# A change to a kernel

A Trainium2 kernel in raw Bass for eight cores. Each change is traced through the code before it is run; then its result is given, and at the end why.

## The inputs

From the reference program:

~~~python
kernel_name = 'mk_hybrid_d1_jaxref_r8_827d92'
~~~

The reference program's inputs, by name, type and shape, before any split over the cores:

~~~text
L0_attn_a_x: float32 [2, 1024, 128]
L0_attn_a_Wq: float32 [128, 128]
L0_attn_a_bq: float32 [128]
L0_attn_a_Wkd: float32 [128, 64]
L0_attn_a_bkd: float32 [64]
L0_attn_a_Wku: float32 [32, 256]
L0_attn_a_bku: float32 [256]
L0_attn_a_Wo: float32 [128, 128]
L0_attn_a_bo: float32 [128]
L0_attn_b_W_q: float32 [128, 128]
L0_attn_b_W_k: float32 [128, 128]
L0_attn_b_W_v: float32 [128, 128]
L0_attn_b_W_o: float32 [128, 128]
L0_attn_b_W_down_kv: float32 [128, 32]
L0_attn_b_W_up_k: float32 [32, 128]
L0_attn_b_W_up_v: float32 [32, 128]
L0_ffn_gate_w: float32 [64, 128]
L0_ffn_gate_bias: float32 [64]
L0_ffn_eg_w: float32 [64, 64, 128]
L0_ffn_eu_w: float32 [64, 64, 128]
L0_ffn_ed_w: float32 [64, 128, 64]
L0_ffn_sg_w: float32 [128, 128]
L0_ffn_su_w: float32 [128, 128]
L0_ffn_sd_w: float32 [128, 128]
~~~

## The kernel

This version passes the check below. Parts that the changes do not touch are left out, as marked.

~~~python
from contextlib import ExitStack
import concourse.bass as bass
from concourse import mybir
F32 = mybir.dt.float32
BF16 = mybir.dt.bfloat16
F16 = mybir.dt.float16
ALU = mybir.AluOpType
ACT = mybir.ActivationFunctionType
AX = mybir.AxisListType
U32 = mybir.dt.uint32
P = 128
B, T, C, H = 2, 1024, 128, 16
D = C // H
CORES = 8
KT = T // P
OWN = B * KT // CORES
PAIRS_OF_TILES = KT // OWN
HG = 4
NG = H // HG
BANK = 512
E, I, TOPK, GROUPS, TOPG = 64, 64, 6, 8, 4
PAIRS = E // 2
LAT = 32
EPS = 1e-5
XS, WS, HS = 16.0, 256.0, 16.0
QS = 16.0
TERMS = 3
LS = 4.0
LROWS = TERMS * LAT
DECAY = 0.01
BELOW = -1e30
ROWS1, PITCH1 = TERMS * D, 32
# ... lines 33 to 39 stand in the diff
    def __init__(self, nc, whole, scope, label, like=None):
        self.nc, self.whole, self.scope, self.label = nc, whole, scope, label
        self.sems, self.like = {}, like.sems if like else {}
    def sem(self, *names):
        for n in names:
            if n not in self.sems:
                self.sems[n] = self.like[n] if n in self.like else \
                    self.whole.enter_context(self.nc.semaphore(f"{n}_{self.label}"))
        made = [self.sems[n] for n in names]
        return made if len(made) > 1 else made[0]
    def sb(self, name, shape, dt):
        return self.scope.enter_context(self.nc.sbuf_tensor(f"{name}_{self.label}", shape, dt))
def clear_semaphores(sp, phases):
    numbers = sorted({s.num for ph in phases for s in ph.sems.values()})
    first = numbers[0]
    for n, after in zip(numbers, numbers[1:] + [None]):
        if after != n + 1:
            sp.sem_clear(range(first, n + 1))
            first = after
def kernel_program(nc, ins, spread, out):
    with ExitStack() as whole:
        def keep(s, shape, dt):
            return whole.enter_context(nc.sbuf_tensor(s, shape, dt))
        ps = whole.enter_context(nc.psum_tensor("ps", [P, 8 * BANK], F32))
        def bank(i, n=1):
            return ps[:, i * BANK:(i + n) * BANK]
        phases = {}
        def phase(label, scope, like=None):
            phases[label] = Phase(nc, whole, scope, label, phases.get(like))
            return phases[label]
        row = lambda a: a.rearrange("(o n) -> o n", o=1)
        first = {"ident": (ins["ident"], [P, P], F32), "factors": (ins["factors"], [P, 16], F32),
                 "wq": (ins["wq"], [P, NG, P], F32), "qk_bias": (ins["qk_bias"], [P, 4 * NG], F32),
                 "wkd": (ins["wkd"], [P, 2, LROWS], F32), "bkd": (ins["bkd"], [LROWS, 2], F32),
                 "wku": (ins["wku"], [LROWS, NG * P + C], F32),
                 "bv": (row(ins["bv"]).broadcast_to([P, C]), [P, C], F32)}
        later = {"ident_h": (ins["ident_h"], [P, P], F16),
                 "causal": (ins["causal"], [P, BANK], F32),
# ... lines 78 to 84 stand in the diff
                  "k_decay": (ins["k_decay"], [LROWS, 2, KPOS2 * P], F32),
                  "q_decay": (ins["q_decay"], [P, OWN * P], F32), "diagonal": (ins["diagonal"], [P, 7 * P], F32)}
        w = {key: keep(f"w_{key}", shape, dt) for group in (first, later) for key, (_, shape, dt) in group.items()}
        x_tok = keep("x_tok", [P, KT, C], F32)
        v_group = keep("v_group", [P, KT, NG, HG, 32], F32)
        wh = keep("wh", [P, PAIRS + 1, 3 * P], F16)
        wl = keep("wl", [P, PAIRS + 1, 3 * P], F16)
        first_loaded, later_loaded, second_loaded = (
            whole.enter_context(nc.semaphore(s)) for s in ("first_loaded", "later_loaded", "second_loaded"))
        attn_first = keep("attn_tok", [P, KT, NG, HG, D], F32)
        with ExitStack() as layer:
            def lb(s, shape, dt):
                return layer.enter_context(nc.sbuf_tensor(s, shape, dt))
            q_stack = lb("q_stack", [P, NG, HG, T], F16)
            k_stack = lb("k_stack", [P, NG, T], F16)
            with ExitStack() as scope:
                x_first = scope.enter_context(nc.sbuf_tensor("x_first", [P, KT, C], F32))
                xnT = scope.enter_context(nc.sbuf_tensor("xnT_1", [P, T], F32))
                q_flat = scope.enter_context(nc.sbuf_tensor("q_flat", [P, NG, T], F16))
                with ExitStack() as norm:
                    norm_phase(nc, phase("norm1", norm), x_first, KT, w, xnT, bank,
                               start=(ins["x"], ins["x_own_order"], x_tok, v_group, first_loaded,
                                      [(w[k], first[k][0]) for k in first], later_loaded,
                                      [(w[k], later[k][0]) for k in later]))
                project_first(nc, phase("project1", scope), w, xnT, v_group, q_flat, q_stack, k_stack, bank)
            with ExitStack() as scope:
                attention_phase(nc, phase("attention1", scope), CausalScores(w, q_stack, k_stack), w, v_group,
                                attn_first, bank, later=(later_loaded, len(later)),
                                aside=(ins["experts"], wh, wl, x_tok))
        w |= {key: keep(f"w_{key}", shape, dt) for key, (_, shape, dt) in second.items()}
        with ExitStack() as layer:
            xh, xl = (layer.enter_context(nc.sbuf_tensor(s, [P, T], F16)) for s in ("xh", "xl"))
            score = layer.enter_context(nc.sbuf_tensor("score", [P, KT, E], F32))
            with ExitStack() as scope:
                xnT = scope.enter_context(nc.sbuf_tensor("xnT_2", [P, T], F32))
# ... lines 120 to 126 stand in the diff
            def lb(s, shape, dt):
                return layer.enter_context(nc.sbuf_tensor(s, shape, dt))
            q_stack = lb("q_stack2", [P, STACKS2, PER2, OWN * P], F16)
            k_stack = lb("k_stack2", [P, STACKS2, KPOS2 * P], F16)
# ... lines 131 to 137 stand in the diff
                project_second(nc, phase("project2", scope, "project1"), w, xnT, v_group, q_flat, q_stack, keys, bank)
            with ExitStack() as scope:
                attention_phase(nc, phase("attention2", scope, "attention1"), DecayedScores(w, q_stack, k_stack), w, v_group,
                                attn_tok, bank, keys=keys)
            xh, xl = (lb(s, [P, OWN * P], F16) for s in ("xh2", "xl2"))
            score = lb("score2", [P, OWN, E], F32)
            with ExitStack() as scope:
                xnT = scope.enter_context(nc.sbuf_tensor("xnT_4", [P, OWN * P], F32))
# ... lines 146 to 152 stand in the diff
    width = per * P
    chunks = tiles // per
    ident = w["ident"]
    stats = ph.sb("stats", [P, tiles, 6], F32)
    mv = ph.sb("mv", [P, tiles, 2], F32)
    ve = ph.sb("ve", [P, 4, tiles], F32)
    xn = ph.sb("xn", [P, tiles, C], F32)
    if attention:
        attnT = ph.sb("attnT", [P, tiles * P], F32)
    (attn_turned, attn_ready, out_ps, added, stat_ready, var_ready, preset, rstd_ready, shift_ready, turned,
     xnT_ready, high_ready, logits_ps) = ph.sem(
        "attn_turned", "attn_ready", "out_ps", "added", "stat_ready", "var_ready", "preset", "rstd_ready",
        "shift_ready", "turned", "xnT_ready", "high_ready", "logits_ps")
    xn_ready = [ph.sem(f"xn_ready{k}") for k in range(chunks)]
    by_dve = range(1 if chunks > 1 else 0, chunks)
    if start:
        x_loaded = [ph.sem(f"x_loaded{k}") for k in range(chunks)]
    def some(k):
# ... lines 171 to 173 left out
    def chunk(k):
        return slice(k * width, (k + 1) * width)
    def columns(t):
        return slice(t % per * P, (t % per + 1) * P)
    with nc.Block() as block:
        if start:
            x_in, x_own_order, x_tok, v_group, first_loaded, first, later_loaded, later = start
            @block.sync
            def _(sp):
                x_tiles = x_in.rearrange("(t p) c -> p t c", p=P)
                for k in range(chunks):
                    sp.dma_start(x[:, part(k), :], x_tiles[:, part(k), :]).then_inc(x_loaded[k], 16)
                for dst, src in first:
                    sp.dma_start(dst.ap(), src).then_inc(first_loaded, 16)
                for dst, src in later:
                    sp.dma_start(dst.ap(), src).then_inc(later_loaded, 16)
                sp.dma_start(x_tok[:, :, :], x_own_order.rearrange("(t p) c -> p t c", p=P)).then_inc(later_loaded, 16)
        @block.vector
        def _(dve):
            def statistics(k):
                if attention:
                    dve.wait_ge(out_ps, k + 1)
                    rows = x[:, part(k), :].rearrange("p t c -> p (t c)")
                    nc.vector.tensor_tensor(rows, rows, bank(2 + k % 2)[:, 0:width], ALU.add).then_inc(added, 1)
                    dve.wait_ge(added, k + 1)
# ... lines 199 to 206 left out
                nc.vector.tensor_scalar(ve[:, 0, part(k)], mv[:, part(k), 1], EPS, None, ALU.add).then_inc(var_ready, 1)
            def normalise(k):
# ... lines 209 to 212 left out
                if k in by_dve:
                    dve.wait_ge(shift_ready, k + 1)
                    for t in some(k):
                        nc.vector.tensor_scalar(xn[:, t, :], x[:, t, :], ve[:, 2, t:t + 1], ve[:, 3, t:t + 1],
                                                ALU.mult, ALU.add).then_inc(xn_ready[k], 1)
# ... lines 218 to 240 left out
        def _(pe):
# ... lines 242 to 264 left out
            for t in range(tiles):
                pe.wait_ge(xn_ready[t // per], t % per + 1)
                nc.tensor.transpose(bank(4 + t // per)[:, columns(t)], xn[:, t, :], ident[:, :]).then_inc(turned, 1)
# ... lines 268 to 272 left out
        def _(act):
            if attention:
                for k in range(chunks):
                    act.wait_ge(attn_turned, k + 1)
                    nc.scalar.activation(attnT[:, chunk(k)], bank(k % 2)[:, 0:width], ACT.Copy).then_inc(attn_ready, 1)
# ... lines 278 to 285 left out
            for k in range(chunks):
                act.wait_ge(turned, per * (k + 1))
                nc.scalar.activation(xnT[:, chunk(k)], bank(4 + k)[:, 0:width], ACT.Copy).then_inc(xnT_ready, 1)
# ... lines 289 to 299 left out
def project_first(nc, ph, w, xnT, v_group, q_flat, q_stack, k_stack, bank):
    chunks = T // BANK
    per = BANK // P
# ... lines 303 to 310 left out
    RING = 4
    taken = ph.sb("high_of_low_rows", [P, RING, BANK], F16)
    (scaled, weight_high, weight_split, gelu_ps, gelu_ready, lat_ready, lat_taken, lat_split, qk_ps, taken_ready,
     stacked, v_ps, placed, cleared) = ph.sem(
# ... lines 315 to 318 left out
    def chunk(k):
        return slice(k * BANK, (k + 1) * BANK)
    with nc.Block() as block:
# ... lines 322 to 325 left out
        def _(sp):
            sp.wait_ge(cleared, 1)
            for g in range(NG):
                sp.wait_ge(stacked, (g + 1) * chunks)
                for h in range(HG):
                    rows = slice(PITCH1 * h, PITCH1 * (h + 1))
                    sp.dma_start(q_stack[rows, g, h, :], q_flat[rows, g, :]).then_inc(placed, 16)
            sp.wait_ge(placed, 16 * NG * HG)
        @block.tensor
        def _(pe):
# ... lines 336 to 339 left out
            pe.wait_ge(scaled, 2)
            for j, (o, g, k) in enumerate(jobs):
                if j >= RING:
                    pe.wait_ge(stacked, j - RING + 1)
# ... lines 344 to 358 left out
        def _(act):
# ... lines 360 to 366 left out
            act.wait_ge(scaled, 2)
            for j, (o, g, k) in enumerate(jobs):
# ... lines 369 to 373 left out
                if j >= RING:
                    act.wait_ge(stacked, j - RING + 1)
# ... lines 376 to 380 left out
        def _(dve):
            nc.vector.tensor_scalar(wq[:, :, :], w["wq"][:, :, :], QS, None, ALU.mult).then_inc(scaled, 1)
            nc.vector.tensor_scalar(bias[:, :], w["qk_bias"][:, :], QS, None, ALU.mult).then_inc(scaled, 1)
            dve.wait_ge(scaled, 2)
            dve.wait_ge(weight_high, 1)
            nc.vector.scalar_tensor_tensor(out=wku[:, :], in0=w["wku"][:, :], scalar=LS, in1=wku_high[:, :],
                                           op0=ALU.mult, op1=ALU.subtract).then_inc(weight_split, 1)
            for j, (o, g, k) in enumerate(jobs):
# ... lines 389 to 399 left out
                nc.vector.scalar_tensor_tensor(
                    out=stacks[o][:, g, chunk(k)], in0=bank(4 + j % RING),
                    scalar=bias[:, 2 * o * NG + g:2 * o * NG + g + 1], in1=taken[:, j % RING, :],
                    op0=ALU.add, op1=ALU.subtract).then_inc(stacked, 1)
# ... lines 404 to 410 left out
def project_second(nc, ph, w, xnT, v_group, q_flat, q_stack, keys, bank):
    chunks = T // BANK
    per = BANK // P
# ... lines 414 to 425 left out
    RING, TAKEN = 6, 3
    taken = ph.sb("k_high_of_low_rows", [P, TAKEN, BANK], F16)
    (kv_ps, kv_ready, lat_ps, raw_ready, plain_taken, plain_split, weight_high, weight_split, q_ps, value_ready,
     q_taken_ready, q_stacked, k_ps, k_taken_ready, k_stacked, v_ps, placed, cleared) = ph.sem(
# ... lines 430 to 432 left out
    side_ready, side_taken, side_split = ([ph.sem(f"{n}{c}") for c in range(len(pieces))]
# ... lines 434 to 437 left out
    def chunk(k):
        return slice(k * BANK, (k + 1) * BANK)
# ... lines 440 to 444 left out
    with nc.Block() as block:
        @block.sync
        def _(sp):
            sp.wait_ge(cleared, 1)
            sp.wait_ge(q_stacked, STACKS2)
            for h in range(PER2):
                rows = slice(PITCH2 * h, PITCH2 * (h + 1))
                sp.dma_start(q_stack[rows, :, h, :], q_flat[rows, :, :]).then_inc(placed, 16)
            sp.wait_ge(placed, 16 * PER2)
        @block.tensor
        def _(pe):
# ... lines 456 to 460 left out
            for k in range(chunks):
                nc.tensor.matmul(bank(k), w["b_wk"][:, :], xnT[:, chunk(k)], start=True, stop=False)
                nc.tensor.matmul(bank(k), w["b_wv"][:, :], xnT[:, chunk(k)], start=False, stop=True).then_inc(kv_ps, 1)
# ... lines 464 to 483 left out
        def _(act):
# ... lines 485 to 496 left out
            for k in range(chunks):
                act.wait_ge(kv_ps, k + 1)
                nc.scalar.activation(kv[:, chunk(k)], bank(k), ACT.Copy).then_inc(kv_ready, 1)
# ... lines 500 to 502 left out
                nc.scalar.activation(raw[:, chunk(k)], bank(k)[0:LROWS, :], ACT.Copy, scale=LS).then_inc(raw_ready, 1)
# ... lines 504 to 507 left out
            nc.scalar.activation(plain_high[:, :], raw[:, :], ACT.Copy, scale=low(LROWS, MSIDE)).then_inc(plain_taken, 1)
# ... lines 509 to 518 left out
        def _(dve):
            dve.wait_ge(weight_high, 1)
            nc.vector.scalar_tensor_tensor(out=wu[:, :, :], in0=w["b_wu"][:, :, :], scalar=LS, in1=wu_high[:, :, :],
                                           op0=ALU.mult, op1=ALU.subtract).then_inc(weight_split, 1)
            def query(s):
# ... lines 524 to 526 left out
                nc.vector.tensor_tensor(value[:, s % VALUES, :], bank(QB + s % VALUES)[:, 0:own], w["q_decay"][:, :],
                                        ALU.mult).then_inc(value_ready, 1)
            def decay(c):
# ... lines 530 to 532 left out
                nc.vector.tensor_tensor(sides[:, :, piece(c)],
                                        latents.rearrange("p (o n) -> p o n", o=1).broadcast_to([LROWS, 2, n]),
                                        w["k_decay"][:, :, piece(c)], ALU.mult).then_inc(side_ready[c], 1)
            def split(c):
                dve.wait_ge(side_taken[c], 1)
                nc.vector.tensor_tensor(sides3[:, :, piece(c)], sides[:, :, piece(c)], side_high[:, :, piece(c)],
                                        ALU.subtract).then_inc(side_split[c], 1)
# ... lines 540 to 555 left out
            for j, (s, c) in enumerate(jobs):
                dve.wait_ge(k_taken_ready, j + 1)
                nc.vector.tensor_tensor(k_stack[:, s, piece(c)], key_bank(j), taken[:, j % TAKEN, 0:pieces[c][1]],
                                        ALU.subtract).then_inc(k_stacked, 1)
# ... lines 560 to 565 left out
        def _(pool):
            def query(s):
                pool.wait_ge(q_taken_ready, s + 1)
                nc.gpsimd.tensor_tensor(q_flat[:, s, :], value[:, s % VALUES, :], q_taken[:, s % VALUES, :],
                                        ALU.subtract).then_inc(q_stacked, 1)
# ... lines 571 to 574 left out
            nc.gpsimd.tensor_tensor(plain3[:, :], raw[:, :], plain_high[:, :], ALU.subtract).then_inc(plain_split, 1)
            for s in range(2 * chunks, STACKS2):
                query(s)
class DecayedKeys:
    TAKEN = 3
# ... lines 580 to 595 left out
class CausalScores:
# ... lines 597 to 607 left out
    def units(self):
        half = KT // 2
        units = []
# ... lines 611 to 627 left out
class DecayedScores:
# ... lines 629 to 641 left out
    def units(self):
        units = []
# ... lines 644 to 653 left out
    def banks(self):
        own = OWN * P
        before = [(0, 0, 0, own, 0, 0, False), (1, 1, P, own, 0, 0, False)]
        after = [(KT, 0, 0, P, P, P, True), (KT + 1, 1, 0, own, own, own + P, True)]
        whole = [(j, j, 0, own) for j in range(OWN, KT)]
        def at(j, col):
# ... lines 660 to 662 left out
def attention_phase(nc, ph, scores, w, v_group, attn_tok, bank, later=None, aside=None, keys=None):
    ident = w["ident"]
    units, steps = scores.units(), scores.banks()
    QT = scores.query_tiles
    Q = QT * P
    NU, NS = len(units), len(steps)
# ... lines 669 to 683 left out
    if aside:
        experts, wh, wl, x_tok = aside
# ... lines 686 to 697 left out
    key_taken_ready = ph.sem("key_taken_ready")
    (slot_full, slot_free, st_full, exp_done, pv_done, o_ready, max_ready, inverse_ready, preset,
     raw_high, raw_times, raw_low, selected) = ph.sem(
        "slot_full", "slot_free", "st_full", "exp_done", "pv_done", "o_ready", "max_ready",
        "inverse_ready", "preset", "raw_high", "raw_times", "raw_low", "selected")
    moved = [ph.sem(f"moved_by_{e}") for e in ("dve", "pool")]
    max_loaded = [ph.sem(f"max_loaded{g}") for g in range(NG)]
    raw_loaded = [ph.sem(f"raw_loaded{b}") for b in range(2)]
# ... lines 706 to 735 left out
    passed, turn, turned = 0, None, 0
# ... lines 737 to 766 left out
    with nc.Block() as block:
        @block.sync
        def _(sp):
            if aside:
                def load(b):
                    if b >= 2:
                        sp.wait_ge(raw_low, b - 1)
# ... lines 774 to 777 left out
            for g in range(NG):
                sp.wait_ge(slot_free, number["MT", g, 0, 0] + 1)
                for h in range(HG):
                    sp.dma_start(scores.max_row(g, h), max_neg[h * QT:(h + 1) * QT, g, :]).then_inc(max_loaded[g], 16)
# ... lines 782 to 786 left out
        def _(pe):
            if later:
                pe.wait_ge(later[0], 16 * (later[1] + 1))
            for kind, g, a, b in order:
                if kind in ("S", "K", "MT", "ON"):
                    n = number[kind, g, a, b]
                    at = slot_bank(n)
                    if slots_before(n) > 0:
                        pe.wait_ge(slot_free, slots_before(n))
                if kind == "K":
                    s, c = keys.jobs(g)[a]
                    keys.product(at[:, 0:keys.pieces[c][1]], s, c).then_inc(slot_full, 1)
# ... lines 799 to 805 left out
                elif kind == "MT":
                    pe.wait_ge(max_ready, g + 1)
                    nc.tensor.transpose(at[0:MR, 0:P], row_max[:, :], ident[:, :]).then_inc(slot_full, 1)
# ... lines 809 to 841 left out
        def _(act):
# ... lines 843 to 856 left out
            for g in range(NG):
                for s in range(NS):
                    n = g * NS + s
                    width = sum(q1 - q0 for _, _, q0, q1, _, _, _ in steps[s])
# ... lines 861 to 872 left out
                    if aside and 0 <= b < BATCHES:
# ... lines 874 to 877 left out
                        else:
                            act.wait_ge(raw_times, b + 1)
                            nc.scalar.activation(next(halves_of(b)), raw[:, b % 2, :], ACT.Copy).then_inc(raw_high, 1)
# ... lines 881 to 885 left out
        def own_order(pool, g):
# ... lines 887 to 898 left out
            for j in range(1, n):
                nc.gpsimd.tensor_tensor(pair(attn_tok, g, j), kept(g, n - 1 + j), kept(g, 2 * n - 2 + j), ALU.add)
                nc.gpsimd.tensor_tensor(kept(g, j) if j < n - 1 else pair(attn_tok, g, 0), kept(g, j - 1), kept(g, j),
                                        ALU.add).then_inc(moved[1], 1)
                pool.wait_ge(moved[1], n * g + 1 + j)
        @block.vector
        def _(dve):
# ... lines 906 to 909 left out
            turns = 0
# ... lines 911 to 926 left out
            for n, (kind, g, a, b) in enumerate(slots):
                at = slot_bank(n)
                dve.wait_ge(slot_full, n + 1)
                if kind == "S":
                    h, places, width, table = units[a][1]
# ... lines 932 to 949 left out
                elif kind == "K":
# ... lines 951 to 954 left out
                    nc.vector.tensor_tensor(keys.k_stack[:, s, keys.piece(c)], at[:, 0:size],
                                            key_taken[:, job % keys.TAKEN, 0:size], ALU.subtract).then_inc(slot_free, 1)
# ... lines 957 to 959 left out
                else:
# ... lines 961 to 963 left out
                    dve.wait_ge(inverse_ready, turns)
                    nc.vector.tensor_tensor(
                        attn[:, a * o_tiles:(a + 1) * o_tiles, g, :, :], view[:, :, :, 0:D],
                        inverse[:, g, a, :, :].rearrange("p k (h o) -> p k h o", o=1).broadcast_to([P, o_tiles, HG, D]),
                        ALU.mult).then_inc(slot_free, 1)
# ... lines 969 to 972 left out
        def _(pool):
# ... lines 974 to 980 left out
            def split(b):
                high, low = halves_of(b)
                pool.wait_ge(raw_high, b + 1)
                nc.gpsimd.tensor_tensor(low, raw[:, b % 2, :], high, ALU.subtract).then_inc(raw_low, 1)
            def order_group(g):
                pool.wait_ge(slot_free, number["ON", g, O_BANKS - 1, 0] + 1)
                own_order(pool, g)
            if aside:
                pool.wait_ge(later[0], 16 * (later[1] + 1))
                nc.gpsimd.tensor_tensor(x_tok[:, :, :], x_tok[:, :, :],
                                        w["bo"][:, :].rearrange("p (o c) -> p o c", o=1).broadcast_to([P, KT, C]),
                                        ALU.add)
            for n in range(NG * NS):
                select(n)
                if aside:
                    if n % NS == LAG + 1 and n > NS:
                        order_group(n // NS - 1)
                    if n >= 3 and n % 2 and (n - 3) // 2 < BATCHES:
                        split((n - 3) // 2)
def split_product(nc, dst, high_w, low_w, high, low, first, last):
# ... lines 1001 to 1007 stand in the diff
    tokens = tiles * P
    SG, SE = 8 - TOPG, 8 - TOPK
    BIG = 1e30
    ident, ident_h = w["ident"], w["ident_h"]
    best = ph.sb("best", [P, tiles, GROUPS + SG], F32)
    best_left = ph.sb("best_left", [P, tiles, GROUPS + SG], F32)
    chosen = ph.sb("chosen", [P, tiles, GROUPS], F32)
    masked = ph.sb("masked", [P, tiles, E + SE], F32)
# ... lines 1016 to 1027 stand in the diff
    hh = ph.sb("hh", [P, RING, width], F16)
    hl = ph.sb("hl", [P, RING, width], F16)
# ... lines 1030 to 1052 stand in the diff
            if over:
                clear_semaphores(sp, over)
            if loads:
# ... lines 1056 to 1071 stand in the diff
                rows = out.rearrange("(t p) c -> p t c", p=P)
                for k in range(chunks):
                    sp.wait_ge(added, k + 1)
                    sp.dma_start(rows[:, per * k:per * (k + 1), :], x_tok[:, per * k:per * (k + 1), :])\
                        .then_inc(stored, 16)
                sp.wait_ge(stored, 16 * chunks)
        @block.tensor
        def _(pe):
            def product(dst, p, m, high, low, first, last):
                cols = slice(m * P, (m + 1) * P)
                return split_product(nc, dst, wh[:, p, cols], wl[:, p, cols], high, low, first, last)
            def down(u):
                p, k = units[u]
# ... lines 1085 to 1113 stand in the diff
                if u >= 2:
                    pe.wait_ge(silu_done, u - 1)
                product(bank(GATE + u % 2)[:, 0:width], p, 0, xh[:, chunk(k)], xl[:, chunk(k)], True, True)\
                    .then_inc(gate_ps, 1)
                if u >= 2:
                    pe.wait_ge(gated_done, u - 1)
                product(bank(UP + u % 2)[:, 0:width], p, 1, xh[:, chunk(k)], xl[:, chunk(k)], True, True)\
# ... lines 1121 to 1127 stand in the diff
                if u >= LAG:
# ... lines 1129 to 1134 stand in the diff
        @block.scalar
        def _(act):
            def high(u):
                act.wait_ge(hidden_done, u + 1)
                if u >= RING:
# ... lines 1140 to 1151 stand in the diff
                    .then_inc(y_ready, 1)
            for u, (p, k) in enumerate(units):
                act.wait_ge(gate_ps, u + 1)
                if u >= RING:
                    act.wait_ge(gated_done, u - RING + 1)
                nc.scalar.activation(act_g[:, u % RING, :], bank(GATE + u % 2)[:, 0:width], ACT.Silu,
                                     scale=1.0 / (XS * WS)).then_inc(silu_done, 1)
                if u == 2:
                    copy_weights(0)
                if u >= 1:
                    high(u - 1)
                if u % UNITS == TURN and k + 1 < chunks:
                    copy_weights(k + 1)
                if u % UNITS == LAG and k:
                    copy_sums(k - 1)
            high(NU - 1)
            copy_sums(chunks - 1)
        @block.vector
        def _(dve):
            links = 0
            def link(ins_):
                nonlocal links
                links += 1
                ins_.then_inc(step, 1)
                dve.wait_ge(step, links)
            def route(k):
                some = slice(per * k, per * (k + 1))
                in_chunk = range(per * k, per * (k + 1))
                link(nc.vector.tensor_tensor(
# ... lines 1181 to 1192 left out
                link(last)
                yield
                link(nc.vector.tensor_tensor(chosen[:, some, :], best_left[:, some, 0:GROUPS], best[:, some, 0:GROUPS],
                                             ALU.not_equal))
                for g in range(GROUPS):
                    e = E // GROUPS
                    last = nc.vector.tensor_tensor(
                        masked[:, some, g * e:(g + 1) * e], score[:, some, g * e:(g + 1) * e],
                        chosen[:, some, g:g + 1].broadcast_to([P, per, e]), ALU.mult)
                link(last)
                yield
                for t in in_chunk:
                    last = nc.vector.max(top[:, 1, t, :], masked[:, t, :])
                link(last)
                yield
                for t in in_chunk:
                    last = nc.vector.match_replace(left[:, t, :], top[:, 1, t, :], masked[:, t, :], -BIG)
                link(last)
                yield
                link(nc.vector.tensor_tensor(score[:, some, :], left[:, some, 0:E], masked[:, some, 0:E], ALU.not_equal))
                yield
                link(nc.vector.tensor_tensor(score[:, some, :], score[:, some, :], masked[:, some, 0:E], ALU.mult))
                yield
                link(nc.vector.tensor_reduce(total[:, 0, some], score[:, some, :], AX.X, ALU.add))
                link(nc.vector.tensor_scalar(total[:, 1, some], total[:, 0, some], 1e-8, None, ALU.add))
                link(nc.vector.reciprocal(total[:, 0, some], total[:, 1, some]))
                link(nc.vector.tensor_scalar(total[:, 1, some], total[:, 0, some], HS, None, ALU.mult))
                yield
# ... lines 1221 to 1231 stand in the diff
                nc.vector.scalar_tensor_tensor(out=gated[:, u % RING, :], in0=bank(UP + u % 2)[:, 0:width],
                                               scalar=HS / (XS * WS), in1=act_g[:, u % RING, :], op0=ALU.mult,
                                               op1=ALU.mult).then_inc(gated_done, 1)
                dve.wait_ge(gated_done, u + 1)
                if u >= RING:
                    dve.wait_ge(low_done, u - RING + 1)
                nc.vector.tensor_copy(hidden[:, u % RING, :], gated[:, u % RING, :]).then_inc(hidden_done, 1)
            def weighted(u):
                dve.wait_ge(up_ps, u + 1)
                dve.wait_ge(silu_done, u + 1)
                nc.vector.scalar_tensor_tensor(out=gated[:, u % RING, :], in0=bank(UP + u % 2)[:, 0:width],
# ... lines 1243 to 1263 stand in the diff
            for u, (p, k) in enumerate(units):
                if u and p == PAIRS:
                    shared(u)
                elif u:
                    weighted(u)
                if u == 3 and k + 1 < chunks:
                    steps = route(k + 1)
                if 3 <= u < UNITS and k + 1 < chunks:
                    next(steps, None)
                if u % UNITS == OUTPUT + 1 and k:
                    add_sums(k - 1)
            add_sums(chunks - 1)
        @block.gpsimd
        def _(pool):
            nc.gpsimd.memset(best[:, :, GROUPS:], BIG).then_inc(filled, 1)
            nc.gpsimd.memset(masked[:, :, E:], BIG).then_inc(filled, 1)
            for u in range(NU):
                pool.wait_ge(high_done, u + 1)
                if u >= RING:
                    pool.wait_ge(down_done, u - RING + 1)
                nc.gpsimd.tensor_tensor(hl[:, u % RING, :], hidden[:, u % RING, :], hh[:, u % RING, :], ALU.subtract)\
                    .then_inc(low_done, 1)
def kernel(**inputs):
    import numpy as np
    import concourse.bacc as bacc
    from concourse.bass_utils import run_bass_kernel_spmd
    def get(n):
        return np.asarray(inputs[n])
    def in_rows(a, heads, pitch, copies):
        a = a.reshape(a.shape[:-1] + (H // heads, heads, 1, D))
        a = np.concatenate([a] * copies, -2).reshape(a.shape[:-2] + (copies * D,))
        a = np.concatenate([a, np.zeros(a.shape[:-1] + (pitch - copies * D,), np.float32)], -1)
        return a.reshape(a.shape[:-3] + (H // heads, heads * pitch))
    def low_rows(kept, heads, pitch, copies):
        one = np.zeros((heads, pitch), np.float32)
# ... lines 1299 to 1305 left out
    shared["wkd"] = np.stack([np.concatenate([wkd[:, half]] * TERMS, 1) for half in (slice(LAT), slice(LAT, None))], 1)
# ... lines 1307 to 1311 left out
    def bias_rows(b, kept, top):
        rows = in_rows(b, HG, PITCH1, TERMS)
        rows.reshape(NG, HG, PITCH1)[:, :, ROWS1] = top
        low = np.where(low_rows(kept, HG, PITCH1, TERMS) > 0, rows, np.zeros_like(rows))
        return [rows, low]
    shared["qk_bias"] = np.concatenate(bias_rows(get("L0_attn_a_bq"), 1, 0.0) + bias_rows(bku[:C], 2, QS)).T
# ... lines 1318 to 1320 left out
    shared["b_wd"] = np.concatenate([get("L0_attn_b_W_down_kv")] * TERMS, 1)
    def one_side(side):
        rows = in_rows(get("L0_attn_b_W_up_k"), PER2, PITCH2 // 2, TERMS).reshape(LAT, STACKS2, PER2, PITCH2 // 2)
        pad = np.zeros((LAT, STACKS2, PER2, PITCH2), np.float32)
        pad[..., side * TERMS * D:(side + 1) * TERMS * D] = rows[..., :TERMS * D]
        return np.concatenate([pad.reshape(LAT, -1), get("L0_attn_b_W_up_v")], 1)
    shared["b_wu"] = np.concatenate([np.stack([one_side(0), one_side(1)], 1)] * TERMS)
    shared["gate_w"] = get("L0_ffn_gate_w").T
    shared["gate_bias"] = get("L0_ffn_gate_bias")
    def up(a, s):
        return np.concatenate([get(a).reshape(PAIRS, P, C), get(s)[None]]).transpose(0, 2, 1)
    down = np.concatenate([get("L0_ffn_ed_w").transpose(0, 2, 1).reshape(PAIRS, P, C), get("L0_ffn_sd_w").T[None]])
    experts = np.concatenate([up("L0_ffn_eg_w", "L0_ffn_sg_w"), up("L0_ffn_eu_w", "L0_ffn_su_w"), down], 2)
    shared["experts"] = experts.transpose(1, 0, 2).reshape(P, -1)
    eye = np.eye(P, dtype=np.float32)
    shared["ident"], shared["ident_h"] = eye, eye.astype(np.float16)
    at = np.arange(P)
    above = (at[None, :] > at[:, None]) * np.float32(BELOW)
    causal = np.zeros((P, BANK), np.float32)
    causal[:, BANK - P:] = above
    shared["causal"] = causal
# ... lines 1342 to 1348 stand in the diff
                              np.zeros((PITCH2 - ROWS2, len(before)))])
        return (QS * np.concatenate([one] * PER2)).astype(np.float32)
    feeds = []
    x = get("L0_attn_a_x")
    for core in range(CORES):
        b, own = divmod(core, PAIRS_OF_TILES)
        feed = dict(shared)
        places = list(range(PAIRS_OF_TILES))
        places[0], places[own] = places[own], places[0]
        n = OWN * P
        feed["x"] = x[b]
        feed["x_own_order"] = np.concatenate([x[b, j * n:(j + 1) * n] for j in places])
        t = np.concatenate([np.arange(j * n, (j + 1) * n) for j in places + [own]]) - float(own * n)
        before = np.concatenate([np.full(n, j <= own) for j in places] + [np.zeros(n)])
        sides = np.stack([before * np.exp(DECAY * np.minimum(t, n)), (1 - before) * np.exp(-DECAY * np.maximum(t, 0))])
        feed["k_decay"] = np.repeat(sides[None], LROWS, 0).astype(np.float32)
        q = np.arange(n, dtype=np.float64)
        feed["q_decay"] = side_rows(np.exp(-DECAY * q), np.exp(DECAY * q))
        factors = np.zeros((P, 16), np.float32)
# ... lines 1368 to 1378 left out
    ins = {key[3:]: nc.dram_tensor(key, a.shape, mybir.dt.from_np(a.dtype), kind="ExternalInput").ap()
           for key, a in feeds[0].items()}
    out = nc.dram_tensor("out_0", (OWN * P, C), F32, kind="ExternalOutput").ap()
    spread = nc.dram_tensor("routing_weights", (E, T), F32, kind="Internal").ap()
# ... lines 1383 to 1385 left out
~~~

## The check

Each version is built for the chip and then run in the instruction-level simulator with its race detector on. The run must end, and the outputs must be finite and agree with the reference within bounds. A version can fail by a data race, a semaphore race, a deadlock, NaN or inf, wrong values, a read of memory that it has not written, or a refusal by the build. The simulator fills memory that was never written with NaN and refuses most reads of bytes that still belong to an earlier tile.

## Change 1, to the kernel above

~~~diff
--- before.py
+++ after.py
@@ -33,7 +33,6 @@
 ROWS2, PITCH2 = 2 * TERMS * D, 64
 PER2 = P // PITCH2
 STACKS2 = H // PER2
-PICKED = 8
 WU2 = STACKS2 * P + C
 KPOS2 = KT + OWN
 class Phase:
@@ -78,7 +77,7 @@
                  "wo": (ins["wo"], [P, C], F32), "bo": (row(ins["bo"]).broadcast_to([P, C]), [P, C], F32),
                  "gate": (ins["gate_w"], [P, E], F32),
                  "gate_bias": (row(ins["gate_bias"]).broadcast_to([P, E]), [P, E], F32),
-                 "pick": (ins["pick"], [P, PICKED, P], F16)}
+                 "pick": (ins["pick"], [P, PAIRS, P], F16)}
         second = {"b_wk": (ins["b_wk"], [P, C], F32), "b_wv": (ins["b_wv"], [P, C], F32),
                   "b_wd": (ins["b_wd"], [P, LROWS], F32), "b_wq": (ins["b_wq"], [P, STACKS2, P], F32),
                   "b_wu": (ins["b_wu"], [LROWS, 2, WU2], F32), "b_wo": (ins["b_wo"], [P, C], F32),
@@ -120,7 +119,7 @@
                 norm_phase(nc, phase("norm2", scope), x_tok, KT, w, xnT, bank, halves=(xh, xl, score),
                            attention=(attn_first, w["wo"]))
             with ExitStack() as scope:
-                moe_phase(nc, phase("moe1", scope), w, x_tok, KT, xh, xl, score, wh, wl, bank, PICKED // 2, spread,
+                moe_phase(nc, phase("moe1", scope), w, x_tok, KT, xh, xl, score, wh, wl, bank,
                           loads=(second_loaded, [(w[k], second[k][0]) for k in second]),
                           over=[phases[n] for n in ("norm1", "project1", "attention1")])
         with ExitStack() as layer:
@@ -131,7 +130,7 @@
             attn_tok = lb("attn_tok2", [P, OWN, NG, HG, D], F32)
             keys = DecayedKeys(nc, w, lb("wu3", [LROWS, 2, WU2], F16), lb("sides3", [LROWS, 2, KPOS2 * P], F16), k_stack)
             with ExitStack() as scope:
-                xnT = scope.enter_context(nc.sbuf_tensor("xnT_3", [P, T], F32))
+                xnT = attn_first[:, :, :, :, :].rearrange("p t g h d -> p (t g h d)")
                 q_flat = scope.enter_context(nc.sbuf_tensor("q_flat2", [P, STACKS2, OWN * P], F16))
                 with ExitStack() as norm:
                     norm_phase(nc, phase("norm3", norm, "norm1"), x_tok, KT, w, xnT, bank)
@@ -146,7 +145,7 @@
                 norm_phase(nc, phase("norm4", scope), x_tok, OWN, w, xnT, bank, halves=(xh, xl, score),
                            attention=(attn_tok, w["b_wo"]))
             with ExitStack() as scope:
-                moe_phase(nc, phase("moe2", scope), w, x_tok, OWN, xh, xl, score, wh, wl, bank, PICKED, spread, out)
+                moe_phase(nc, phase("moe2", scope), w, x_tok, OWN, xh, xl, score, wh, wl, bank, out)
 LOGITS = 6
 def norm_phase(nc, ph, x, tiles, w, xnT, bank, halves=None, attention=None, start=None):
     per = min(4, tiles)
@@ -1001,7 +1000,7 @@
     nc.tensor.matmul(dst, high_w, low, start=first, stop=False)
     nc.tensor.matmul(dst, low_w, high, start=False, stop=False)
     return nc.tensor.matmul(dst, high_w, high, start=False, stop=last)
-def moe_phase(nc, ph, w, x_tok, tiles, xh, xl, score, wh, wl, bank, picked, spread, out=None, loads=None, over=()):
+def moe_phase(nc, ph, w, x_tok, tiles, xh, xl, score, wh, wl, bank, out=None, loads=None, over=()):
     per = min(4, tiles)
     width = per * P
     chunks = tiles // per
@@ -1016,12 +1015,9 @@
     left = ph.sb("left", [P, tiles, E + SE], F32)
     top = ph.sb("top", [P, 2, tiles, 8], F32)
     total = ph.sb("total", [P, 2, tiles], F32)
-    halves = ph.sb("weight_halves", [P, per, 2, E], F16)
-    comb = ph.sb("comb", [P, width], F16)
-    comb_rows = ph.sb("comb_rows", [E, tokens], F32)
+    halves = ph.sb("weight_halves", [P, tiles, 2, E], F16)
+    comb = ph.sb("comb", [P, tokens], F16)
     RING, LAG = 4, 3
-    WIDE = 4
-    wide = ph.sb("wide", [P, WIDE, width], F32)
     act_g = ph.sb("act_g", [P, RING, width], F32)
     gated = ph.sb("gated", [P, RING, width], F32)
     hidden = ph.sb("hidden", [P, RING, width], F32)
@@ -1030,23 +1026,32 @@
     yT = ph.sb("yT", [P, tokens], F32)
     ACC, GATE, UP, WEIGHT = 0, 2, 4, 6
     (filled, step, weights_ready, comb_ps, comb_ready, gate_ps, up_ps, weight_ps, silu_done, gated_done,
-     hidden_done, high_done, low_done, down_done, y_ready, turned, added, stored, rows_stored) = ph.sem(
+     hidden_done, high_done, low_done, down_done, y_ready, turned, added, stored) = ph.sem(
         "filled", "step", "weights_ready", "comb_ps", "comb_ready", "gate_ps", "up_ps", "weight_ps",
         "silu_done", "gated_done", "hidden_done", "high_done", "low_done", "down_done", "y_ready", "turned", "added",
-        "stored", "rows_stored")
-    wide_loaded = [ph.sem(f"wide_loaded{i}") for i in range(WIDE)]
+        "stored")
     order = [PAIRS] + list(range(PAIRS))
     units = [(p, k) for k in range(chunks) for p in order]
     NU, UNITS = len(units), len(order)
-    by_pick = [u for u, (p, k) in enumerate(units) if p < picked and k == 0]
-    by_load = [u for u, (p, k) in enumerate(units) if p < PAIRS and u not in by_pick]
+    picks = [u for u, (p, k) in enumerate(units) if p < PAIRS]
     EARLY_STEPS = 4
     TURN = UNITS // 2
     OUTPUT = LAG + 2
     def chunk(k):
         return slice(k * width, (k + 1) * width)
-    def weight_bank(u):
-        return bank(WEIGHT + (by_pick.index(u) + 1) % 2)[:, 0:width]
+    turns = []
+    for u in range(NU + 1):
+        if u == 2:
+            turns.append(("W", 0))
+        if u - 1 in picks:
+            turns.append(("P", u - 1))
+        if u % UNITS == TURN and u // UNITS + 1 < chunks:
+            turns.append(("W", u // UNITS + 1))
+        if u % UNITS == OUTPUT and u >= UNITS:
+            turns.append(("T", u // UNITS - 1))
+    turns.append(("T", chunks - 1))
+    def turn_bank(kind, n):
+        return bank(WEIGHT + turns.index((kind, n)) % 2)
     with nc.Block() as block:
         @block.sync
         def _(sp):
@@ -1056,16 +1061,6 @@
                 loaded, some = loads
                 for dst, src in some:
                     sp.dma_start(dst.ap(), src).then_inc(loaded, 16)
-            for n, u in enumerate(by_load):
-                p, k = units[u]
-                if n == 0 or k != units[by_load[n - 1]][1]:
-                    sp.wait_ge(comb_ready, k + 2)
-                    sp.dma_start(spread[:, chunk(k)], comb_rows[:, chunk(k)]).then_inc(rows_stored, 16)
-                    sp.wait_ge(rows_stored, 16 * (k + 1))
-                if n >= WIDE:
-                    sp.wait_ge(hidden_done, by_load[n - WIDE] + 1)
-                rows = spread[2 * p:2 * p + 2, chunk(k)].rearrange("e (o n) -> e o n", o=1)
-                sp.dma_start(wide[:, n % WIDE, :], rows.broadcast_to([2, I, width])).then_inc(wide_loaded[n % WIDE], 16)
             if loads:
                 sp.wait_ge(loaded, 16 * len(some))
             if out is not None:
@@ -1085,29 +1080,34 @@
                 pe.wait_ge(low_done, u + 1)
                 product(bank(ACC + k)[:, 0:width], p, 2, hh[:, u % RING, :], hl[:, u % RING, :], p == PAIRS,
                         p == PAIRS - 1).then_inc(down_done, 1)
+            def bank_free(kind, n):
+                at = turns.index((kind, n))
+                if at >= 2:
+                    before, m = turns[at - 2]
+                    if before == "P":
+                        pe.wait_ge(hidden_done, m + 1)
+                    elif before == "W":
+                        pe.wait_ge(comb_ready, m + 1)
+                    else:
+                        pe.wait_ge(added, m + 1)
             def turn_weights(k):
+                bank_free("W", k)
                 pe.wait_ge(weights_ready, k + 1)
-                if k == 0:
-                    turns = bank(WEIGHT + 1).bitcast(F16)
-                    for t in range(per):
-                        last = nc.tensor.transpose(turns[:, t * P:(t + 1) * P],
-                                                   halves[:, t].rearrange("p m e -> p (m e)"), ident_h[:, :])
-                    last.then_inc(comb_ps, 1)
                 for t in range(per):
-                    last = nc.tensor.transpose(bank(WEIGHT)[0:E, t * P:(t + 1) * P], score[:, per * k + t, :], ident[:, :])
+                    last = nc.tensor.transpose(turn_bank("W", k).bitcast(F16)[:, t * P:(t + 1) * P],
+                                               halves[:, per * k + t].rearrange("p m e -> p (m e)"), ident_h[:, :])
                 last.then_inc(comb_ps, 1)
             def pick(u):
-                n = by_pick.index(u)
-                if n < 2:
-                    pe.wait_ge(comb_ready, n + 1)
-                else:
-                    pe.wait_ge(hidden_done, by_pick[n - 2] + 1)
-                nc.tensor.matmul(weight_bank(u), w["pick"][:, units[u][0], :], comb[:, :], start=True, stop=True)\
+                p, k = units[u]
+                bank_free("P", u)
+                pe.wait_ge(comb_ready, k + 1)
+                nc.tensor.matmul(turn_bank("P", u)[:, 0:width], w["pick"][:, p, :], comb[:, chunk(k)], start=True, stop=True)\
                     .then_inc(weight_ps, 1)
             def turn_sums(k):
+                bank_free("T", k)
                 pe.wait_ge(y_ready, k + 1)
                 for t in range(per * k, per * (k + 1)):
-                    last = nc.tensor.transpose(bank(WEIGHT + k)[:, t % per * P:(t % per + 1) * P],
+                    last = nc.tensor.transpose(turn_bank("T", k)[:, t % per * P:(t % per + 1) * P],
                                                yT[:, t * P:(t + 1) * P], ident[:, :])
                 last.then_inc(turned, 1)
             for u, (p, k) in enumerate(units):
@@ -1121,7 +1121,7 @@
                     .then_inc(up_ps, 1)
                 if u == 2:
                     turn_weights(0)
-                if u - 1 in by_pick:
+                if u - 1 in picks:
                     pick(u - 1)
                 if u % UNITS == TURN and k + 1 < chunks:
                     turn_weights(k + 1)
@@ -1129,6 +1129,7 @@
                     down(u - LAG)
                 if u % UNITS == OUTPUT and k:
                     turn_sums(k - 1)
+            pick(NU - 1)
             for u in range(NU - LAG, NU):
                 down(u)
             turn_sums(chunks - 1)
@@ -1140,12 +1141,9 @@
                     act.wait_ge(down_done, u - RING + 1)
                 nc.scalar.activation(hh[:, u % RING, :], hidden[:, u % RING, :], ACT.Copy).then_inc(high_done, 1)
             def copy_weights(k):
-                if k == 0:
-                    act.wait_ge(comb_ps, 1)
-                    nc.scalar.activation(comb[:, :], bank(WEIGHT + 1).bitcast(F16)[:, 0:width], ACT.Copy)\
-                        .then_inc(comb_ready, 1)
-                act.wait_ge(comb_ps, k + 2)
-                nc.scalar.activation(comb_rows[:, chunk(k)], bank(WEIGHT)[0:E, 0:width], ACT.Copy).then_inc(comb_ready, 1)
+                act.wait_ge(comb_ps, k + 1)
+                nc.scalar.activation(comb[:, chunk(k)], turn_bank("W", k).bitcast(F16)[:, 0:width], ACT.Copy)\
+                    .then_inc(comb_ready, 1)
             def copy_sums(k):
                 act.wait_ge(down_done, UNITS * (k + 1))
                 nc.scalar.activation(yT[:, chunk(k)], bank(ACC + k)[:, 0:width], ACT.Copy, scale=1.0 / (HS * WS))\
@@ -1221,11 +1219,11 @@
                 scaled = nc.vector.tensor_tensor(
                     score[:, some, :], score[:, some, :],
                     total[:, 1, some].rearrange("p (t o) -> p t o", o=1).broadcast_to([P, per, E]), ALU.mult)
-                if k == 0:
-                    link(scaled)
-                    link(nc.vector.tensor_copy(halves[:, :, 0, :], score[:, some, :]))
-                    scaled = nc.vector.tensor_tensor(halves[:, :, 1, :], score[:, some, :], halves[:, :, 0, :], ALU.subtract)
-                scaled.then_inc(weights_ready, 1)
+                link(scaled)
+                link(nc.vector.tensor_copy(halves[:, some, 0, :], score[:, some, :]))
+                yield
+                nc.vector.tensor_tensor(halves[:, some, 1, :], score[:, some, :], halves[:, some, 0, :], ALU.subtract)\
+                    .then_inc(weights_ready, 1)
             def shared(u):
                 dve.wait_ge(up_ps, u + 1)
                 dve.wait_ge(silu_done, u + 1)
@@ -1243,21 +1241,15 @@
                                                scalar=1.0 / (XS * WS), in1=act_g[:, u % RING, :], op0=ALU.mult,
                                                op1=ALU.mult).then_inc(gated_done, 1)
                 dve.wait_ge(gated_done, u + 1)
-                if u in by_pick:
-                    dve.wait_ge(weight_ps, by_pick.index(u) + 1)
-                    weights = weight_bank(u)
-                else:
-                    n = by_load.index(u)
-                    dve.wait_ge(wide_loaded[n % WIDE], 16 * (n // WIDE + 1))
-                    weights = wide[:, n % WIDE, :]
+                dve.wait_ge(weight_ps, picks.index(u) + 1)
                 if u >= RING:
                     dve.wait_ge(low_done, u - RING + 1)
-                nc.vector.tensor_tensor(hidden[:, u % RING, :], weights, gated[:, u % RING, :], ALU.mult)\
+                nc.vector.tensor_tensor(hidden[:, u % RING, :], turn_bank("P", u)[:, 0:width], gated[:, u % RING, :], ALU.mult)\
                     .then_inc(hidden_done, 1)
             def add_sums(k):
                 dve.wait_ge(turned, k + 1)
                 rows = x_tok[:, per * k:per * (k + 1), :].rearrange("p t c -> p (t c)")
-                nc.vector.tensor_tensor(rows, rows, bank(WEIGHT + k)[:, 0:width], ALU.add).then_inc(added, 1)
+                nc.vector.tensor_tensor(rows, rows, turn_bank("T", k)[:, 0:width], ALU.add).then_inc(added, 1)
             for n, _ in enumerate(route(0)):
                 if n == EARLY_STEPS:
                     shared(0)
@@ -1342,7 +1334,7 @@
     diagonal = np.ones((P, 7 * P), np.float32)
     diagonal[:, 3 * P:4 * P] = np.exp(-2 * DECAY * np.maximum(0, at[None, :] - at[:, None]))
     shared["diagonal"] = diagonal
-    r, p, c = np.arange(P)[:, None, None], np.arange(PICKED)[None, :, None], np.arange(P)[None, None, :]
+    r, p, c = np.arange(P)[:, None, None], np.arange(PAIRS)[None, :, None], np.arange(P)[None, None, :]
     shared["pick"] = (r % E == 2 * p + c // I).astype(np.float16)
     def side_rows(before, after):
         one = np.concatenate([np.repeat(before[None], TERMS * D, 0), np.repeat(after[None], TERMS * D, 0),
~~~

### Trace

1. Hunks in diff order:
 - `PICKED` is deleted; `pick` becomes `[P, PAIRS, P]` F16.
 - Both `moe_phase` calls lose `picked` and `spread`.
 - The second layer's `xnT` becomes a view of `attn_first`.
 - `halves` and `comb` grow to all tiles; `comb_rows`, `wide`, `wide_loaded` and `rows_stored` go.
 - `by_pick`/`by_load` become `picks`; a list `turns` assigns banks 6 and 7 through `turn_bank`.
 - The sync queue loses the DRAM round trip.
 - On PE, `bank_free` is new; `turn_weights`, `pick` and `turn_sums` use it; `pick(NU - 1)` is added after the loop.
 - On ACT, `copy_weights` makes one copy per chunk.
 - On DVE, `route` gains a `yield` and fills `halves` for every chunk; `weighted` and `add_sums` read `turn_bank`.
 - The host builds `pick` for 32 pairs.

2. Names and shapes. `spread` remains a parameter of `kernel_program` and is merely unused. The host array `(r % E == 2 * p + c // I)` has shape [128, 32, 128], matching `[P, PAIRS, P]`, and is loaded with the `later` group. No printed line still names `PICKED`, `by_pick`, `weight_bank` or `wide`.

3. The `xnT` view. `attn_first` is [128, 8, 4, 4, 8], so the merged free size is 8·4·4·8 = 1024 = T in F32. Its last printed reader is norm2, through `attention=(attn_first, w["wo"])`, two blocks before norm3 writes it. The norm3 line `nc.scalar.activation(xnT[:, chunk(k)], ...)` writes columns 0..511 and 512..1023 before project2 reads them. Closed on the order of the phases.

4. Space. `pick` grows by 24·128·2 = 6144 bytes per partition for the whole kernel. In moe1, `halves` grows by 1024 and `comb` by 1024, while `wide` (4·512·4 = 8192) and `comb_rows` (4096) go, a net fall of 4096. Layer two frees 4096. Attention1 gains the 6144 alone; its other buffers are in omitted lines, so the total cannot be formed.

5. The list `turns` for moe1: `per` = 4, `width` = 512, `chunks` = 2, `UNITS` = 33, `NU` = 66, `TURN` = 16, `OUTPUT` = 3 + 2 = 5. Units 0 and 33 are the shared expert, so they are not in `picks`.
 - u = 2 appends W0 (index 0), then P1 (1). u = 3 appends P2 (2).
 - u = 16 appends P15 (15), then W1 (16). u = 17 appends P16 (17).
 - u = 33 appends P32 (33). u = 34 appends nothing. u = 35 appends P34 (34).
 - u = 38 appends P37 (37), then T0 (38), because 38 % 33 = 5.
 - u = 39 appends P38 (39). u = 40 appends P39 (40).
 - u = 66 appends P65 (66), and T1 ends the list at 67.
 PE issues in the same order, its final `pick(NU - 1)` matching u = 66.

6. First trips. P1 waits only for `comb_ready` 1. P2 (bank 6, two after W0) waits for `comb_ready` 1. P3 waits for `hidden_done` 2, which `weighted(1)` supplies. ACT reaches `copy_weights(0)` after the SiLU of u = 2, and PE issues that unit's gate product before `turn_weights(0)`. Does `pick(1)` then starve? No: `last.then_inc(comb_ps, 1)` precedes it on PE and lets ACT proceed.

7. Does the new `yield` make chunk 1's weights late? PE stands in `turn_weights(1)` at u = 16 with `pe.wait_ge(weights_ready, 2)`, and P16 follows it at u = 17. DVE must therefore finish `route(1)` before `weighted(16)`, that is, in the calls at u = 3..15, thirteen `next` calls. The printed part of `route` has eight yields including the new one. Some may lie in lines 1181 to 1192, which are left out; up to four there would still fit. This stays open, with no failure shown.

8. W1's turn. W1 (index 16, bank 6) waits for P14, `hidden_done` 15. P17 (index 18) waits for `comb_ready` 2, from ACT's `copy_weights(1)` at its u = 16. That call follows `high(15)`, which needs `hidden_done` 16. P15 was issued before `turn_weights(1)`, so `weighted(15)` completes. Closed.

9. T0's turn. At PE u = 38, `bank_free("T", 0)` looks at index 36, P36, and waits for `hidden_done` 37. P36 was issued at u = 37, so this is met. `y_ready` 1 comes from `copy_sums(0)` on ACT at u = 36, after `down_done` 33; `down(32)` is issued at PE u = 35. The transposes then raise `turned` to 1. Closed.

10. Who frees T0's bank, and when? P38 (index 39, bank 7) looks at P37 and passes once `hidden_done` is 38. P39 (index 40, bank 6) looks at index 38, T0, and takes the branch `pe.wait_ge(added, m + 1)`, i.e. `added` ≥ 1. PE meets it at u = 40 inside `pick(39)`.
 The increment is in `add_sums(0)`: `nc.vector.tensor_tensor(rows, rows, turn_bank("T", k)[:, 0:width], ALU.add).then_inc(added, 1)`. DVE calls it under `if u % UNITS == OUTPUT + 1 and k:`, so at u = 39. In that same trip the earlier branch `elif u: weighted(u)` runs first, as `weighted(39)`.
 `weighted(39)` contains `dve.wait_ge(weight_ps, picks.index(u) + 1)`. Of units 0..38, units 0 and 33 are not picks, so `picks.index(39)` = 37 and the wait is for 38.

11. Can `weight_ps` reach 38 without `pick(39)`? Each pick increments it once. After P38 the picks issued are units 1..32 (32) and 34..38 (5), 37 in all. Only `pick(39)` brings 38, and PE is held before that matmul by `added` ≥ 1. No other printed line increments moe1's `added`, and the sync queue only waits on it when `out` is given.
 So PE waits for DVE's `add_sums(0)`, which stands behind `weighted(39)` on the same queue, and that waits for PE's `pick(39)`. The cycle closes on every schedule. The Trainium skill's PSUM page says to guard PSUM by bank; the guard here is right in kind, but its release comes one unit too late in DVE's order.

12. Remaining places. In moe2, `chunks` = 1: W0 is index 0, P1..P32 are 1..32, T0 is 33 and last, so no pick follows a T turn and this cycle does not arise there. The `pick` matmul has both operands in F16 with K = 128 and writes at most 512 F32 columns, one bank. The F16 transposes have even, aligned runs, as the skill's PSUM page asks. The DVE product reads one PSUM tensor (`turn_bank`) and one SBUF tensor, within the one-PSUM-input limit.

13. Weighing: the wait cycle of steps 10 and 11 in moe1 is certain whatever the timing. The open items (attention1's space, the hidden yields) are only possible. The forecast is a hang in moe1 at unit 39, PE at `added` ≥ 1 and DVE at `weight_ps` ≥ 38.

Verdict before the run: it deadlocks (chance of passing: 3 in 100).

### Result

The version deadlocked.

~~~text
DeadlockException: Deadlock detected!
simulate(): machine quiescent with 5 timeline(s) still parked — deadlock:
  Core 0: DVE waits for PE, PE waits for DVE.
  Core 0: DVE is stuck at I-4330 (EventSemaphore, just before kernel.py:1247): weight_ps_moe1 (Sem178) is 37 and must be >= 38. PE I-3151 (Matmult, kernel.py:1104) would add 1, but comes 1 instruction after I-3150, where PE is stuck; 26 more instructions would add to it.
  Core 0: PE is stuck at I-3150 (EventSemaphore, just before kernel.py:1104): added_moe1 (Sem187) is 0 and must be >= 1. DVE I-4333 (TensorTensor, kernel.py:1252) would add 1, but comes 2 instructions after I-4330, where DVE is stuck; 1 more instruction would add to it.
  Core 0: ACT is stuck at I-3793 (EventSemaphore, just before kernel.py:1142): hidden_done_moe1 (Sem181) is 39 and must be >= 40. DVE I-4331 (TensorTensor, kernel.py:1247) would add 1, but comes 1 instruction after I-4330, where DVE is stuck; 26 more instructions would add to it.
  Core 0: PL is stuck at I-4636 (EventSemaphore, just before kernel.py:1276): high_done_moe1 (Sem182) is 39 and must be >= 40. ACT I-3794 (Activation, kernel.py:1142) would add 1, but comes 1 instruction after I-3793, where ACT is stuck; 26 more instructions would add to it.
  Core 0: SP is stuck at I-4728 (EventSemaphore, just after kernel.py:1063): barrier_Pool_Activation_PE_DVE_SP_release (Sem97) is 0 and must be >= 1. PL I-4731 (EventSemaphore, just before kernel.py:237) would add 4, but comes 57 instructions after I-4636, where PL is stuck; 5 more instructions would add to it.
~~~

## Trying a fix

Steps 10 and 11 found this cycle: DVE at `weight_ps` 37 of 38 is `weighted(39)`, PE at `added` 0 of 1 is `pick(39)`. ACT, PL and SP follow DVE. `add_sums(0)` must precede `weighted(39)`; unit 38 suffices, since `turn_sums(0)` precedes `pick(38)`.

~~~diff
--- before.py
+++ after.py
@@ -1263,5 +1263,5 @@
                 if 3 <= u < UNITS and k + 1 < chunks:
                     next(steps, None)
-                if u % UNITS == OUTPUT + 1 and k:
+                if u % UNITS == OUTPUT and k:
                     add_sums(k - 1)
             add_sums(chunks - 1)
~~~

`add_sums(0)` now follows `weighted(38)`. Its `turned` 1 needs `hidden_done` 37 and `y_ready` 1, neither of which depends on unit 39, so DVE supplies `added` 1 before PE's `pick(39)`. T1 comes after the last pick and moe2 has one chunk, so neither repeats the cycle. The remaining risk is a fault the hang hid in the second layer, where `xnT` now shares `attn_first`; the phase order covers it. Chance of passing: 90 in 100.

The patched version passed the check.

The run confirms that with `add_sums(0)` after `weighted(38)` both layers finish, race-free in the simulator, with outputs within bounds; the patched version was not run on a chip. The patch cures the wait cycle and keeps the whole change. DVE now waits for `turned` before `weighted(39)`, not after it. `add_sums(1)` still follows the last unit and needs no mending.

## Why change 1 failed

The deciding rule comes from the code: each engine passes its waits in program order. Before the change, second-chunk weights came from `wide` by DMA and `pick` never waited for `added`, so the late `add_sums` was harmless. A chip would hang too, since the Trainium skill's debugging page names unsatisfiable semaphore waits as a cause (not run there).

The trace in hindsight. Steps 10 and 11 decided it and hold: the counts they give are the ones at which PE and DVE parked.

Steps 4 and 7 rested on left-out lines. The 4096 bytes that step 4 has layer two free are those of `xnT_3`, which was held only through norm3 and project2, so attention2 gains the full 6144 bytes of `pick` as well. The program was built, which settles the doubt about space in every phase, and the `hidden_done` count in the message shows that `route(1)` finished in time in spite of the new `yield`. The trace named no second fault, and the patched version, which differs only in where `add_sums` stands, showed none.

To carry over. When a change makes two engines share rotating PSUM banks among several kinds of use, check for each bank-free wait that the releasing instruction stands, on its own queue, before any wait that needs the product that the freed bank will hold, or anything else that the waiting engine issues after its bank-free wait.
